# A change to a kernel

A Trainium2 kernel in Tile for eight cores. Each change is traced through the code before it is run; then its result is given, and at the end why.

## The inputs

From the reference program:

~~~python
kernel_name = 'mk_vit_tower_d1_tok_img512_a37709'
~~~

The reference program's inputs, by name, type and shape, before any split over the cores:

~~~text
x: bfloat16 [64, 256, 257, 2]
L0_tok_sqrt_eig: bfloat16 [1, 256, 257]
L0_tok_pct: bfloat16 [257, 256, 256]
L0_attn_K: bfloat16 [512, 512]
L0_attn_temperature: bfloat16 [1]
L0_attn_bias: bfloat16 [1]
L0_ffn_W: bfloat16 [7, 160, 160]
L0_ffn_b: bfloat16 [7, 160]
~~~

## The kernel

This version passes the check below.

~~~python
import ml_dtypes
import numpy as np
import concourse.bass as bass
from concourse import mybir
from concourse.libnrt import PhysicalAddress, get_dma_mask_from_physical, logical_to_physical_core_id
BF = mybir.dt.bfloat16
F32 = mybir.dt.float32
ACT = mybir.ActivationFunctionType
ALU = mybir.AluOpType
AX = mybir.AxisListType
EPS = 1e-5
NI = 8
WIN = (0, 122)
WL = 134
MAGIC = 25165824.0
def input_shard_spec():
    return {}
def rank0_target(arm):
    me = arm.pa.phys
    t = logical_to_physical_core_id(arm.logical - arm.logical % 8)
    return PhysicalAddress.from_phys(t), get_dma_mask_from_physical(me, t), arm.logical % 8
def bf16(a):
    return np.ascontiguousarray(np.asarray(a, np.float32).astype(ml_dtypes.bfloat16))
def constants():
    p = np.arange(128)
    j = np.arange(256)
    f = np.empty((4, 128, 256))
    for par in range(2):
        m = 32 * (p // 16) + 2 * (p % 16) + par
        f[par * 2] = 2 * np.cos(2 * np.pi * np.outer(m, j) / 512)
        f[par * 2 + 1] = -2 * np.sin(2 * np.pi * np.outer(m, j) / 512)
    f[0, 0] = 1
    f[1, 0] = np.cos(np.pi * j)
    ft = f.reshape(512, 256).T.copy()
    ft[:, 0] = 0
    ident = np.zeros((128, 144), np.float32)
    ident[:, 8:136] = np.eye(128)
    band = np.zeros((128, 2, WL), np.float32)
    for a in range(2):
        s = np.arange(128)[:, None] + a * 128
        t = WIN[a] + np.arange(WL)[None]
        band[:, a] = np.where((t >= s - 6) & (t < s + 6), 0.0, -10000.0)
    sel = np.zeros((128, 2, 4, 32), np.float32)
    for q in range(2):
        sel[0, q, :, q] = 1
        sel[1, q, :, 2 + q] = 1
        sel[30, q, :, 4] = 1
    parseval = np.full((128, 4), 2.0)
    parseval[0, 0:2] = 0, 1
    w16 = np.broadcast_to((16 - np.arange(16))[None, None], (128, 4, 16)).reshape(128, 64)
    i16 = np.broadcast_to(2 * np.arange(16)[None, None], (128, 16, 16)).reshape(128, 256)
    return dict(
        f=bf16(f.transpose(1, 0, 2)),
        ft=bf16(ft.reshape(2, 128, 512).transpose(1, 0, 2)),
        small=bf16(np.concatenate([ident, w16, i16, sel.reshape(128, 256), band.reshape(128, 2 * WL), parseval], 1)),
    )
def kernel(tc, ins, outs):
    nc = tc.nc
    E_ = mybir.EngineType
    with tc.manual_schedule(engines={E_.PE, E_.Activation, E_.DVE, E_.Pool}):
        body(tc, nc, ins, outs)
def body(tc, nc, ins, outs):
    x, se, pct, kk = ins["x"], ins["L0_tok_sqrt_eig"], ins["L0_tok_pct"], ins["L0_attn_K"]
    temp, bias, w, b = ins["L0_attn_temperature"], ins["L0_attn_bias"], ins["L0_ffn_W"], ins["L0_ffn_b"]
    out = outs[0]
    pid = nc.partition_id()
    groups = [list(range(8))]
    cst = {k: nc.inline_tensor(v, name="cst_" + k) for k, v in constants().items()}
    cp = tc.alloc_tile_pool(name="consts", bufs=1)
    F = cp.tile([128, 4, 256], BF, name="F")
    small = cp.tile([128, 144 + 64 + 256 + 256 + 2 * WL + 4], BF, name="small")
    G = cp.tile([128, 4, 512], BF, name="G")
    WT = cp.tile([128, 7, 160], BF, name="WT")
    WR = cp.tile([128, 7, 160], BF, name="WR")
    WBD = cp.tile([128, 5, 128], BF, name="WBD")
    L0 = cp.tile([128, 2, 160], BF, name="L0")
    W6 = cp.tile([128, 5], BF, name="W6")
    bm = cp.tile([128, 7], F32, name="bm")
    br = cp.tile([128, 7], F32, name="br")
    scal = cp.tile([128, 3], F32, name="scal")
    ones = cp.tile([1, 128], BF, name="ones")
    pw = cp.tile([128, NI, 2], F32, name="pw")
    X0 = cp.tile([128, NI, 2], F32, name="X0")
    XQ2 = cp.tile([128, NI, 2], F32, name="XQ2")
    i16m = cp.tile([128, 16], F32, name="i16m")
    sta = cp.tile([128, 3, NI, 2], F32, name="sta")
    msk = cp.tile([128, 2, 4, 2], F32, name="msk")
    yr = [cp.tile([128, 8, 512], BF, name=f"yr{i}") for i in range(2)]
    Ps = [cp.tile([128, 2, 256], BF, name=f"P{i}") for i in range(2)]
    fis = [cp.tile([128, 2, 128], BF, name=f"fi{i}") for i in range(2)]
    ident = small[:, 0:144]
    id1 = small[:, 8:136]
    w16, i16, sel = small[:, 144:208], small[:, 208:464], small[:, 464:720]
    band = small[:, 720 : 720 + 2 * WL].rearrange("p (a t) -> p a t", a=2)
    parseval = small[:, 720 + 2 * WL :]
    yh = [y[:].rearrange("p r (n a g i) -> p r n a g i", n=4, a=2, g=4) for y in yr]
    ps = tc.alloc_tile_pool(name="ps", bufs=8, space=bass.MemoryType.PSUM)
    def bank(dt=F32, shape=(128, 512)):
        return ps.tile(list(shape), dt, name="bank", tag="bank")
    def copy(i, out_, in_):
        (nc.scalar.copy if i % 2 else nc.vector.tensor_copy)(out_, in_)
    px = tc.alloc_tile_pool(name="px", bufs=2)
    pa = tc.alloc_tile_pool(name="pa", bufs=1)
    xt = pa.tile([128, 2, 64, 64], BF, name="xt")
    co = pa.tile([128, 2, 64, 64], BF, name="co")
    pc = pa.tile([128, 8, 4, 2, 256], BF, name="pc")
    ys = pa.tile([128, 8, 1024], BF, name="ys")
    sv = pa.tile([128, 2, 32], BF, name="sv")
    sv2 = pa.tile([128, 2, 32, 2], BF, name="sv2")
    svn = pa.tile([128, 2, 1], BF, name="svn")
    xn = pa.tile([128, 2, 8, 2], BF, name="xn")
    con = pa.tile([128, 2, 8], BF, name="con")
    pn = pa.tile([128, 2, 256], BF, name="pn")
    FT = pa.tile([128, 2, 512], BF, name="FT")
    Ks = pa.tile([128, 4, 512], BF, name="Ks")
    KR = pa.tile([128, 2, 2, 512], BF, name="KR")
    KF = pa.tile([128, 2, 2, 2, 256], BF, name="KF")
    HT = pa.tile([128, 2, 2, 512], BF, name="HT")
    sc = cp.tile([1, 3], BF, name="sc")
    es = pa.tile([128, 64, 2, 2], F32, name="es")
    er = pa.tile([128, 8, 16, 2], F32, name="er")
    xv = x.rearrange("n (p a) m c -> p a n (m c)", p=128)
    pv = pct.rearrange("m (p a) k -> p m a k", p=128)
    sev = se.rearrange("o (p a) m -> p (o a) m", p=128)
    nc.scalar.dma_start(out=sc[:, 0:1], in_=temp[:].unsqueeze(0))
    nc.scalar.dma_start(out=sc[:, 1:2], in_=bias[:].unsqueeze(0))
    nc.scalar.dma_start(out=sc[:, 2:3], in_=b[6:7, 2:3])
    nc.scalar.dma_start(out=small[:], in_=cst["small"][:])
    nc.sync.dma_start(out=Ks[:], in_=kk.rearrange("(a p) e -> p a e", p=128))
    nc.sync.dma_start(out=FT[:], in_=cst["ft"][:])
    nc.sync.dma_start(out=sv[:], in_=sev[:, :, bass.ds(pid * 32, 32)])
    for g in range(4):
        for a in range(2):
            nc.sync.dma_start(
                out=xt[:, a, g * 16 : (g + 1) * 16, :], in_=xv[:, a, g * 16 : (g + 1) * 16, bass.ds(pid * 64, 64)]
            )
    pv2 = pct[0:256].rearrange("(m two) (p a) k -> p two m a k", two=2, p=128)
    for g in range(8):
        for h, c in ((0, 3), (3, 1)) if g == 7 else ((0, 4),):
            nc.sync.dma_start(out=pc[:, g, h : h + c], in_=pv2[:, g % 2, bass.ds(pid * 16 + g // 2 * 4 + h, c)])
    for a in range(2):
        nc.sync.dma_start(out=xn[:, a], in_=xv.rearrange("p a n (m c) -> p a n m c", c=2)[:, a, bass.ds(pid * 8, 8), 256])
    nc.sync.dma_start(out=svn[:], in_=sev[:, :, 256:257])
    nc.sync.dma_start(out=pn[:], in_=pv[:, 256])
    Wn = pa.tile([128, 7, 160], BF, name="Wn")
    Wn2 = pa.tile([32, 7, 160], BF, name="Wn2")
    bn = pa.tile([7, 160], BF, name="bn")
    nc.sync.dma_start(out=Wn[:], in_=w.rearrange("i e d -> e i d")[0:128])
    nc.sync.dma_start(out=Wn2[:], in_=w.rearrange("i e d -> e i d")[128:160])
    nc.sync.dma_start(out=bn[:], in_=b[:])
    nc.vector.memset(ones[:], 1.0)
    nc.vector.memset(pw[:], -0.5)
    nc.gpsimd.memset(WBD[:], 0.0)
    nc.gpsimd.memset(W6[:], 0.0)
    for p in Ps + fis:
        nc.gpsimd.memset(p[:], 0.0)
    def scalars():
        t = bank()
        nc.tensor.matmul(t[:, 0:3], lhsT=ones[:], rhs=sc[:], start=True, stop=True)
        nc.vector.tensor_copy(scal[:], t[:, 0:3])
        nc.vector.tensor_scalar(scal[:, 2:3], scal[:, 2:3], 2.0, None, ALU.mult)
    def turn(t, o, src, i, half, n, idn):
        if half:
            for q in range(4):
                nc.tensor.transpose(t[32 * q : 32 * q + 32, o : o + n], src[:, i, 128:160], idn)
        else:
            nc.tensor.transpose(t[:, o : o + n], src[:, i, 0:128], idn)
    def weights_side():
        for half, dst in enumerate((WT, WR)):
            t = bank(BF, (128, 1024))
            for i in range(7):
                turn(t, i * 32, Wn2, i, half, 32, id1[0:32, 0:32])
            nc.scalar.copy(dst[:, :, 128:160], t[:, 0:224].rearrange("p (i e) -> p i e", i=7))
    def weights_blocks():
        for q in range(4):
            rows = slice(32 * q, 32 * q + 32)
            nc.gpsimd.tensor_copy(WBD[rows, :, 32 * q : 32 * q + 32], WR[rows, 1:6, 128:160])
        nc.gpsimd.tensor_scalar(W6[:, 0:1], WT[:, 6, 2:3], 2.0, None, ALU.mult)
        for q in range(4):
            rows = slice(32 * q, 32 * q + 32)
            nc.gpsimd.tensor_scalar(W6[rows, q + 1 : q + 2], WR[rows, 6, 2:3], 2.0, None, ALU.mult)
    def weights_main(half):
        t = bank(BF, (128, 1024))
        for i in range(7):
            turn(t, i * 128, Wn, i, half, 128, id1)
        nc.scalar.copy((WT, WR)[half][:, :, 0:128], t[:, 0:896].rearrange("p (i e) -> p i e", i=7))
    def weights_ends():
        t = bank()
        for p in range(2):
            nc.tensor.matmul(t[:, p * 160 : p * 160 + 160], lhsT=sel[:, p * 128 : p * 128 + 128], rhs=WT[:, 0], start=True, stop=True)
        nc.scalar.copy(L0[:], t[:, 0:320].rearrange("p (a e) -> p a e", a=2))
        biases()
    def biases():
        t = bank(BF, (128, 1024))
        nc.tensor.transpose(t[:, 0:7], bn[:, 0:128], id1[0:7, 0:7])
        for q in range(4):
            nc.tensor.transpose(t[32 * q : 32 * q + 32, 8:15], bn[:, 128:160], id1[0:7, 0:7])
        nc.scalar.copy(bm[:], t[:, 0:7])
        nc.scalar.copy(br[:], t[:, 8:15])
    def fold_key():
        for h, op in enumerate((ALU.add, ALU.subtract)):
            nc.vector.tensor_tensor(KR[:, h], Ks[:, 0:2], Ks[:, 2:4], op)
        for h, op in enumerate((ALU.add, ALU.subtract)):
            nc.vector.tensor_tensor(KF[:, :, h], KR[:, :, :, 0:256], KR[:, :, :, 256:512], op)
    def first_half(h):
        for e in range(2):
            t = bank()
            for hr in range(2):
                for d in range(2):
                    nc.tensor.matmul(
                        t[:, hr * 256 : hr * 256 + 256],
                        lhsT=KF[:, hr, h, d, e * 128 : e * 128 + 128],
                        rhs=FT[:, d, hr * 256 : hr * 256 + 256],
                        start=d == 0,
                        stop=d == 1,
                    )
            copy(e, HT[:, h, e], t[:])
    def second_half(q):
        t = bank()
        for h in range(2):
            for e in range(2):
                nc.tensor.matmul(
                    t[:, h * 256 : h * 256 + 256],
                    lhsT=HT[:, h, e, q * 128 : q * 128 + 128],
                    rhs=FT[:, e, h * 256 : h * 256 + 256],
                    start=e == 0,
                    stop=e == 1,
                )
        nc.scalar.copy(G[:, q], t[:])
    fold_key()
    first_half(0)
    first_half(1)
    scalars()
    nc.gpsimd.tensor_scalar(i16m[:], i16[:, 0:16], MAGIC, None, ALU.add)
    nc.gpsimd.tensor_scalar(band, band, scal[:, 0:1], None, ALU.mult)
    nc.vector.tensor_copy(sv2[:], sv[:].unsqueeze(3).to_broadcast([128, 2, 32, 2]))
    for g in range(4):
        for a in range(2):
            sl = slice(g * 16, g * 16 + 16)
            nc.vector.tensor_tensor(
                co[:, a, sl],
                xt[:, a, sl],
                sv2[:, a].rearrange("p m c -> p (m c)").unsqueeze(1).to_broadcast([128, 16, 64]),
                ALU.mult,
            )
    yw = ys[:].rearrange("p s (n a h c i) -> p (s n) a h c i", n=8, a=2, h=2, c=2)
    pend, last = [], [None, None]
    tq = bank()
    def add_squares():
        for g, kt, sq in pend[:2]:
            for mi in range(4):
                for c in range(2):
                    o = kt * 128 + 64 * (g == mi == 0)
                    nc.tensor.matmul(
                        tq[:, o : o + 64],
                        lhsT=id1,
                        rhs=sq[:, mi * 128 : mi * 128 + 128].rearrange("p (n c) -> p n c", c=2)[:, :, c],
                        start=g == kt == mi == c == 0,
                        stop=(g, kt, mi, c) == (7, 1, 3, 1),
                        skip_group_check=True,
                    )
        del pend[:2]
    def square(g, pieces):
        for kt in range(2):
            sq = pa.tile([128, 512], BF, name="sq", bufs=8)
            for lo, hi, ts in pieces:
                nc.scalar.activation(sq[:, lo * 128 : hi * 128], ts[kt][:, lo * 128 : hi * 128], ACT.Square)
            if g > 1 and g % 2:
                nc.vector.tensor_tensor(sq[:], sq[:], last[kt][:], ALU.add)
            if g < 2 or g % 2:
                pend.append((g, kt, sq))
            last[kt] = sq
    before = None
    for g in range(8):
        i0 = g // 2 * 4
        if g in (4, 5, 7):
            add_squares()
        pieces = []
        for lo, hi in ((0, 3), (3, 4)) if g == 7 else ((0, 4),):
            ts = [bank(), bank()]
            pieces.append((lo, hi, ts))
            for kt in range(2):
                for mi in range(lo, hi):
                    m = 2 * (i0 + mi) + g % 2
                    for a in range(2):
                        nc.tensor.matmul(
                            ts[kt][:, mi * 128 : mi * 128 + 128],
                            lhsT=pc[:, g, mi, a, kt * 128 : kt * 128 + 128],
                            rhs=co[:, a, :, 2 * m : 2 * m + 2],
                            start=a == 0,
                            stop=a == 1,
                        )
            for kt in range(2):
                copy(
                    g + kt,
                    yw[:, :, kt, g % 2, :, i0 + lo : i0 + hi],
                    ts[kt][:, lo * 128 : hi * 128].rearrange("p (m n c) -> p n c m", m=hi - lo, c=2),
                )
        if before:
            square(g - 1, before)
        before = pieces
    square(7, before)
    add_squares()
    second_half(0)
    second_half(1)
    weights_side()
    weights_main(0)
    add_squares()
    nc.vector.tensor_copy(es[:], tq[:, 0:256].rearrange("p (k h m) -> p m k h", k=2, h=2))
    nc.vector.tensor_scalar(con[:, 0], xn[:, 0, :, 0], svn[:, 0], None, ALU.mult)
    nc.vector.tensor_scalar(con[:, 1], xn[:, 1, :, 0], svn[:, 1], None, ALU.mult)
    tn = bank()
    for kt in range(2):
        for a in range(2):
            nc.tensor.matmul(
                tn[:, kt * 8 : kt * 8 + 8], lhsT=pn[:, a, kt * 128 : kt * 128 + 128], rhs=con[:, a], start=a == 0, stop=a == 1
            )
    second_half(2)
    second_half(3)
    weights_main(1)
    weights_ends()
    cc1 = tc.collective(replica_groups=groups, shared_outs=[yr[0][:], yr[1][:], er[:]], sems=3)
    cc = cc1.__enter__()
    incs = [0, 0, 0]
    def exchange_half(h):
        incs[h] = cc.remote_dma_broadcast_einops(
            yr[h][:], ys[:, :, h * 512 : h * 512 + 512], remote_sem=cc.sems[h], rearrange="R P S F -> S P R F"
        )
    exchange_half(0)
    incs[2] = cc.remote_dma_broadcast_einops(
        er[:].rearrange("p r i h -> p r (i h)"),
        es[:].rearrange("p (s n) k h -> p s (n k h)", s=8),
        remote_sem=cc.sems[2],
        rearrange="R P S F -> S P R F",
    )
    exchange_half(1)
    cc.wait_inc(cc.sems[0], incs[0], acquire=[yr[0][:]])
    cc.wait_inc(cc.sems[2], incs[2], acquire=[er[:]])
    nyq = pa.tile([128, NI, 2], BF, name="nyq")
    nc.vector.tensor_copy(nyq[:], tn[:, 0:16].rearrange("p (a n) -> p n a", a=2))
    nc.vector.tensor_tensor(XQ2[:], nyq[:], nyq[:], ALU.mult)
    nc.vector.tensor_scalar(XQ2[:], XQ2[:], EPS, None, ALU.add)
    def swap_mean(h):
        sl = slice(h * 4, h * 4 + 4)
        nc.vector.tensor_copy(X0[:, sl], yh[h][:, 0, :, :, 0, 0])
        nc.vector.memset(yh[h][:, 0, :, :, 0, 0], 0.0)
        nc.vector.tensor_copy(yh[h][:, 0, :, :, 1, 0], nyq[:, sl])
    S = [dict() for _ in range(NI)]
    def rsqrt_rows(sl):
        nc.gpsimd.tensor_tensor(sta[:, 1, sl], sta[:, 0, sl], pw[:, 0 : len(range(NI)[sl])], ALU.pow)
        nc.gpsimd.tensor_tensor(sta[:, 2, sl], sta[:, 0, sl], sta[:, 1, sl], ALU.mult)
    def stats():
        nc.vector.memset(er[:, 0, :, 1], 0.0)
        nc.vector.tensor_tensor(er[:, :, :, 0], er[:, :, :, 0], er[:, :, :, 1], ALU.add)
        nc.vector.tensor_reduce(sta[:, 1].rearrange("p n a -> p (n a)"), er[:, :, :, 0].rearrange("p r i -> p i r"), AX.X, ALU.add)
        nc.vector.scalar_tensor_tensor(sta[:, 0], sta[:, 1], 2.0, XQ2[:], ALU.mult, ALU.add)
        rsqrt_rows(slice(0, 1))
    def scale_x(n):
        d = S[n]
        Xn = cp.tile([128, 2, 512], BF, name="Xn", bufs=3)
        d["Xn"] = Xn
        for a in range(2):
            nc.vector.tensor_scalar(
                Xn[:, a].rearrange("p (g r i) -> p r g i", g=4, r=8), yh[n // 4][:, :, n % 4, a], sta[:, 1, n, a : a + 1], None, ALU.mult
            )
    def transpose_x(n):
        d = S[n]
        t = bank(BF, (128, 1024))
        XT = px.tile([128, 4, 256], BF, name="XT")
        d["XT"] = XT
        for q in range(4):
            for a in range(2):
                nc.tensor.transpose(
                    t[:, q * 256 + a * 128 : q * 256 + a * 128 + 128], d["Xn"][:, a, q * 128 : q * 128 + 128], id1
                )
        nc.vector.tensor_copy(XT[:].rearrange("p q s -> p (q s)"), t[:])
    stats()
    swap_mean(0)
    scale_x(0)
    rsqrt_rows(slice(1, 2))
    scale_x(1)
    transpose_x(0)
    transpose_x(1)
    weights_blocks()
    rsqrt_rows(slice(2, NI))
    nc.vector.memset(F[:, 0, 0:1], 0.0)
    nc.sync.dma_start(out=F[:], in_=cst["f"][:])
    cc.wait_inc(cc.sems[1], incs[1], acquire=[yr[1][:]])
    swap_mean(1)
    cc1.__exit__(None, None, None)
    pa.release()
    pr = tc.alloc_tile_pool(name="pr", bufs=1)
    rb = pr.tile([128, 7, NI, 1024], BF, name="rb")
    rp = pr.tile([128, 7, 2, 256], BF, name="rp")
    ob = pr.tile([128, 4, 2, 512], BF, name="ob")
    obs = (ob[:], yr[0][:].rearrange("p (n a) j -> p n a j", n=4))
    def rows_of(n):
        return obs[n // 4][:, n % 4]
    pt = pr.tile([128, 2, 256], BF, name="pt")
    inp = pr.tile([128, 256], BF, name="inp")
    pb = tc.alloc_tile_pool(name="pb", bufs=2)
    p1 = tc.alloc_tile_pool(name="p1", bufs=1)
    coll = tc.collective(replica_groups=groups, shared_outs=[rb[:], rp[:]], sems=NI + 2)
    cc2 = coll.__enter__()
    def key(n, h):
        d = S[n]
        if h == 0:
            d["KY"] = pb.tile([128, 4, 256], BF, name="KY", bufs=1)
        KY = d["KY"]
        if True:
            t = bank()
            for e in range(2):
                for q in range(4):
                    nc.tensor.matmul(
                        t[:, e * 256 : e * 256 + 256],
                        lhsT=G[:, q, (h * 2 + e) * 128 : (h * 2 + e) * 128 + 128],
                        rhs=d["XT"][:, q],
                        start=q == 0,
                        stop=q == 3,
                    )
            nc.scalar.copy(KY[:, h * 2 : h * 2 + 2].rearrange("p e s -> p (e s)"), t[:])
    def logits(n):
        d = S[n]
        t = bank()
        tl = t[:, 0 : 2 * WL].rearrange("p (a t) -> p a t", a=2)
        for a in range(2):
            for q in range(4):
                nc.tensor.matmul(
                    tl[:, a],
                    lhsT=d["KY"][:, q, a * 128 : a * 128 + 128],
                    rhs=d["XT"][:, q, WIN[a] : WIN[a] + WL],
                    start=q == 0,
                    stop=q == 3,
                )
        T = p1.tile([128, 2, WL], F32, name="T")
        nc.scalar.activation(T[:], tl, ACT.Tanh, bias=scal[:, 1:2])
        T2 = T
        nc.vector.scalar_tensor_tensor(
            T2[:].rearrange("p a t -> p (a t)"),
            T[:].rearrange("p a t -> p (a t)"),
            scal[:, 0:1],
            band.rearrange("p a t -> p (a t)"),
            ALU.mult,
            ALU.add,
        )
        mx = pb.tile([128, 5, 2], F32, name="mx", bufs=3)
        nc.vector.tensor_reduce(mx[:, 0], T2[:], AX.X, ALU.max, negate=True)
        d["mx"], d["T2"] = mx, T2
    def softmax(n):
        d = S[n]
        mx = d["mx"]
        for a in range(2):
            nc.scalar.activation(
                Ps[n % 2][:, a, WIN[a] : WIN[a] + WL], d["T2"][:, a], ACT.Exp, bias=mx[:, 0, a : a + 1], accum_out=mx[:, 1, a : a + 1]
            )
    def transpose_p(n):
        d = S[n]
        mx = d["mx"]
        nc.vector.tensor_tensor(mx[:, 2], mx[:, 1], sta[:, 2, n], ALU.mult)
        nc.vector.reciprocal(mx[:, 3], mx[:, 1])
        nc.vector.scalar_tensor_tensor(mx[:, 4], mx[:, 1], EPS, mx[:, 1], ALU.mult, ALU.mult)
        t = bank(BF, (128, 1024))
        for a in range(2):
            for k in range(2):
                nc.tensor.transpose(
                    t[:, k * 256 + a * 128 : k * 256 + a * 128 + 128], Ps[n % 2][:, a, k * 128 : k * 128 + 128], id1
                )
        PT = pb.tile([128, 2, 136], BF, name="PT")
        d["PT"] = PT
        for k in range(2):
            nc.vector.scalar_tensor_tensor(
                PT[:, k],
                ident[:, 8 - 8 * k : 144 - 8 * k],
                d["mx"][:, 2, k : k + 1],
                t[:, k * 376 : k * 376 + 136],
                ALU.mult,
                ALU.add,
            )
    def mix(n):
        d = S[n]
        d["mix"] = []
        for h in range(2):
            t = bank()
            for e in range(2):
                q = h * 2 + e
                for k in range(2):
                    nc.tensor.matmul(
                        t[:, e * 256 + k * 120 : e * 256 + k * 120 + 136],
                        lhsT=d["Xn"][:, k, q * 128 : q * 128 + 128],
                        rhs=d["PT"][:, k],
                        start=k == 0,
                        stop=k == 1,
                        skip_group_check=True,
                    )
            d["mix"].append(t)
    def mix_out(n):
        d = S[n]
        d["Z"] = Z = pb.tile([128, 4, 256], BF, name="Z", bufs=1)
        for h, t in enumerate(d["mix"]):
            (nc.scalar.copy)(
                Z[:, h * 2 : h * 2 + 2].rearrange("p e s -> p (e s)"), t[:]
            )
    def mix_squares(n):
        d = S[n]
        d["lv"] = pb.tile([128, 11, 2], F32, name="lv", bufs=3)
        d["Zq"] = Zq = p1.tile([128, 4, 256], BF, name="Zq")
        nc.vector.tensor_tensor(Zq[:], d["Z"][:], d["Z"][:], ALU.mult)
    def irfft(n):
        d = S[n]
        d["h"] = [bank(), bank()]
        for h in range(2):
            for a in range(2):
                for c in range(2):
                    q = h * 2 + c
                    nc.tensor.matmul(
                        d["h"][a][:, h * 256 : h * 256 + 256],
                        lhsT=d["Z"][:, q, a * 128 : a * 128 + 128],
                        rhs=F[:, q],
                        start=c == 0,
                        stop=c == 1,
                    )
    def irfft_var(n):
        d = S[n]
        mx, lv = d["mx"], d["lv"]
        t = bank()
        for a in range(2):
            for q in range(4):
                nc.tensor.matmul(
                    t[:, a : a + 1],
                    lhsT=d["Zq"][:, q, a * 128 : a * 128 + 128],
                    rhs=parseval[:, q : q + 1],
                    start=q == 0,
                    stop=q == 3,
                )
        nc.vector.tensor_tensor(lv[:, 1], t[:, 0:2], mx[:, 4], ALU.add)
    def irfft_rstd(n):
        lv = S[n]["lv"]
        nc.gpsimd.tensor_tensor(lv[:, 2], lv[:, 1], pw[:, 0], ALU.pow)
        nc.gpsimd.tensor_tensor(lv[:, 3], lv[:, 2], S[n]["mx"][:, 3], ALU.add)
        threshold(n)
    def norm_scale(n):
        d = S[n]
        lv = d["lv"]
        d["E"] = E = p1.tile([128, 2, 256], F32, name="E", bufs=2)
        d["O"] = O = p1.tile([128, 2, 256], F32, name="O", bufs=2)
        def piece(a, h, sl, on_act=True):
            th = d["h"][a][:, h * 256 : h * 256 + 256][:, sl]
            o = (E, O)[h][:, a, sl]
            scale, mean = lv[:, 3, a : a + 1], X0[:, n, a : a + 1]
            if on_act and h:
                nc.scalar.activation(o, th, ACT.Identity, scale=scale)
            elif on_act:
                nc.scalar.activation(o, th, ACT.Identity, bias=mean, scale=scale)
            elif h:
                nc.vector.tensor_scalar(o, th, scale, None, ALU.mult)
            else:
                nc.vector.tensor_scalar(o, th, scale, mean, ALU.mult, ALU.add)
        if n < NI - 1:
            return [
                lambda on_act=True, a=a, h=h: piece(a, h, slice(0, 256), on_act) for a in range(2) for h in range(2)
            ]
        lo, hi = slice(0, 128), slice(128, 256)
        for h in range(2):
            for a in range(2):
                piece(a, h, lo, a == 0)
        return [lambda a=a, h=h: piece(a, h, hi) for a in range(2) for h in range(2)]
    def threshold(n):
        lv = S[n]["lv"]
        e = nc.gpsimd
        e.tensor_tensor(lv[:, 4], lv[:, 1], lv[:, 2], ALU.mult)
        e.tensor_tensor(lv[:, 5], lv[:, 4], S[n]["mx"][:, 3], ALU.mult)
        e.tensor_scalar(lv[:, 7], lv[:, 5], 1.0, 0.5, ALU.add, ALU.mult)
        e.tensor_tensor(lv[:, 6], lv[:, 7], X0[:, n], ALU.add)
    def norm(n):
        d = S[n]
        d["U"] = U = p1.tile([128, 2, 128], F32, name="U", bufs=2)
        (nc.vector if n == NI - 1 else nc.gpsimd).tensor_tensor(U[:], d["E"][:, :, 0:128], d["O"][:, :, 0:128], ALU.add)
    def norm_low(n):
        nc.gpsimd.tensor_tensor(rows_of(n)[:, :, 0:256], S[n]["E"][:], S[n]["O"][:], ALU.add)
    def norm_rest(n):
        nc.gpsimd.tensor_tensor(rows_of(n)[:, :, 256:512], S[n]["E"][:], S[n]["O"][:], ALU.subtract)
        send_image(n)
    def digits(*ns):
        run(zip(*(digit_steps(n) for n in ns)))
    def run(turns):
        for steps in turns:
            for step in steps:
                step()
    def digit_steps(n):
        lv, U = S[n]["lv"], S[n]["U"]
        cm = p1.tile([128, 2, 64], BF, name="cm", bufs=2)
        nb = pb.tile([128, 2, 8], F32, name="nb")
        fi = fis[n // 4][:, :, n % 4 * 32 : n % 4 * 32 + 5]
        v = nc.vector
        compare = [
            lambda a=a: v.scalar_tensor_tensor(
                cm[:, a], U[:, a, 64:128], lv[:, 6, a : a + 1], w16, ALU.is_gt, ALU.mult
            )
            for a in range(2)
        ]
        return compare + [
            lambda: v.reciprocal(lv[:, 8], lv[:, 7]),
            lambda: v.tensor_reduce(nb[:, 0], cm[:].rearrange("p a (i t) -> p (a i) t", t=16), AX.X, ALU.max),
            lambda: v.tensor_tensor(lv[:, 9], U[:, :, 29], X0[:, n], ALU.subtract),
            lambda: v.tensor_scalar(nb[:, 1], nb[:, 0], -1.0, 16.0, ALU.mult, ALU.add),
            lambda: v.tensor_tensor(lv[:, 10], U[:, :, 0], U[:, :, 1], ALU.min),
            lambda: v.scalar_tensor_tensor(fi[:, :, 4], lv[:, 9], 0.5, lv[:, 8], ALU.mult, ALU.mult),
            lambda: v.scalar_tensor_tensor(
                fi[:, :, 0:4],
                nb[:, 0].rearrange("p (a i) -> p a i", a=2),
                0.0,
                nb[:, 1].rearrange("p (a i) -> p a i", a=2),
                ALU.is_gt,
                ALU.mult,
            ),
            lambda: v.tensor_tensor(lv[:, 10], lv[:, 10], lv[:, 6], ALU.is_lt),
            lambda: v.tensor_scalar(msk[:, n // 4, n % 4], lv[:, 10], -64.0, MAGIC, ALU.mult, ALU.add),
        ]
    def features(g):
        t = bank(BF, (128, 1024))
        for a in range(2):
            nc.tensor.transpose(t[:, a * 128 : a * 128 + 128], fis[g][:, a], id1)
        nc.scalar.copy(inp[:], t[:, 0:256])
    def relu(on_act, o, t, bv):
        if on_act:
            nc.scalar.activation(o, t, ACT.Relu, bias=bv)
        else:
            nc.vector.tensor_scalar(o, t, bv, 0.0, ALU.add, ALU.max)
    def ffn_first(g, st, act):
        A = fp[0].tile([128, 4, 512], BF, name="A", tag="A")
        R = fp[0].tile([128, 512], BF, name="R", tag="R")
        ts = [bank() for _ in range(4)]
        tr = bank()
        for p in range(2):
            for j in range(4):
                nc.tensor.matmul(
                    ts[j][:, p * 256 : p * 256 + 256],
                    lhsT=L0[32 * j : 32 * j + 5, p, 0:128],
                    rhs=inp[32 * j : 32 * j + 5],
                    start=True,
                    stop=True,
                    tile_position=(32 * j, 0),
                )
        for p in range(2):
            for j in range(4):
                nc.tensor.matmul(
                    tr[32 * j : 32 * j + 32, p * 256 : p * 256 + 256],
                    lhsT=L0[32 * j : 32 * j + 5, p, 128:160],
                    rhs=inp[32 * j : 32 * j + 5],
                    start=True,
                    stop=True,
                    tile_position=(32 * j, 32 * j),
                )
        for j in range(4):
            relu(j in act, A[:, j], ts[j][:], bm[:, 0:1])
        relu(4 in act, R[:], tr[:], br[:, 0:1])
        st["A"], st["R"] = A, R
    def ffn_mid(g, st, i):
        A, R = st["A"], st["R"]
        A2 = fp[0].tile([128, 4, 512], BF, name="A", tag="A")
        R2 = fp[0].tile([128, 512], BF, name="R", tag="R")
        ts = [bank() for _ in range(4)]
        def main(j):
            nc.tensor.matmul(ts[j][:], lhsT=WT[:, i + 1, 0:128], rhs=A[:, j], start=j < 3, stop=j == 3)
        for j in range(3):
            main(j)
        for j in range(4):
            nc.tensor.matmul(
                ts[j][:],
                lhsT=WR[32 * j : 32 * j + 32, i + 1, 0:128],
                rhs=R[32 * j : 32 * j + 32],
                start=j == 3,
                stop=j < 3,
                tile_position=(32 * j, 0),
            )
        tr = bank()
        nc.tensor.matmul(tr[:], lhsT=WBD[:, i], rhs=R[:], start=True, stop=False, skip_group_check=True)
        for j in range(4):
            nc.tensor.matmul(
                tr[32 * j : 32 * j + 32],
                lhsT=WT[:, i + 1, 128:160],
                rhs=A[:, j],
                start=False,
                stop=True,
                skip_group_check=True,
                tile_position=(0, 32 * j),
            )
        main(3)
        st["A"], st["R"] = A2, R2
        return [
            lambda on_act, j=j: relu(on_act, A2[:, j], ts[j][:], bm[:, i + 1 : i + 2]) for j in range(4)
        ] + [lambda on_act: relu(on_act, R2[:], tr[:], br[:, i + 1 : i + 2])]
    def ffn_last(g, st):
        A, R = st["A"], st["R"]
        t = bank()
        for j in range(4):
            for q in range(4):
                nc.tensor.matmul(
                    t[:, j * 4 + q % 2 * 2 + q // 2 : j * 4 + q % 2 * 2 + q // 2 + 1],
                    lhsT=A[:, j, q * 128 : q * 128 + 128],
                    rhs=W6[:, 0:1],
                    start=j == 0 and q == 0,
                    stop=False,
                    skip_group_check=True,
                )
        for q in range(4):
            nc.tensor.matmul(
                t[:, 0:16].rearrange("p (j b) -> p j b", b=4)[:, :, q % 2 * 2 + q // 2],
                lhsT=R[:, q * 128 : q * 128 + 128],
                rhs=W6[:, 1:5],
                start=False,
                stop=q == 3,
                skip_group_check=True,
            )
        rs = fp[0].tile([128, 2, 16], F32, name="rs", bufs=1)
        nc.vector.tensor_scalar(rs[:, 0], t[:, 0:16], scal[:, 2:3], 0.0, ALU.add, ALU.max)
        nc.vector.scalar_tensor_tensor(
            rs[:, 1].rearrange("p (m q) -> p m q", q=2),
            rs[:, 0].rearrange("p (m q) -> p m q", q=2),
            30.0,
            msk[:, g].rearrange("p j a -> p (j a)").unsqueeze(2).to_broadcast([128, 8, 2]),
            ALU.min,
            ALU.add,
        )
        oh = fp[0].tile([128, 16, 16], BF, name="oh", bufs=1)
        nc.vector.tensor_tensor(
            oh[:],
            i16m[:].unsqueeze(1).to_broadcast([128, 16, 16]),
            rs[:, 1].unsqueeze(2).to_broadcast([128, 16, 16]),
            ALU.is_equal,
        )
        nc.vector.scalar_tensor_tensor(
            pt[:, g].rearrange("p (m j) -> p m j", j=32),
            oh[:].rearrange("p (m q) i -> p m (q i)", q=2),
            2.0,
            obs[g][:, :, :, 128:160].rearrange("p n a j -> p (n a) j"),
            ALU.mult,
            ALU.add,
        )
    ov = out.rearrange("(r i) (a p) j -> i p r a j", i=NI, p=128)
    op = out.rearrange("(r g i) (a p) j -> g p r (i a) j", g=2, i=4, p=128)
    def send(sem, dst_of, src, got):
        for arm in tc.SwitchCoreId([mybir.EngineType.Pool], n=128):
            dst, mask, rank = rank0_target(arm)
            if rank:
                cc2.remote_dma(
                    dst_of(rank - 1), src, remote_sem=sem, pid=dst.pnc, routing_id=dst.rid, dma_engine_mask=mask
                )
            else:
                cc2.wait_entry_barrier(synchronizes=[])
                total = 0
                for r in range(1, 8):
                    ph = logical_to_physical_core_id(arm.logical + r)
                    total += get_dma_mask_from_physical(ph, dst.phys).bit_count()
                cc2.wait_inc(sem, total, acquire=[got])
    def send_image(n):
        send(cc2.sems[n], lambda r: rb[:, r, n], rows_of(n).rearrange("p a j -> p (a j)"), rb[:, :, n])
        for arm in tc.SwitchCoreId([mybir.EngineType.SP], n=128):
            if arm.logical % 8 == 0:
                nc.sync.dma_start(out=ov[n, :, 0], in_=rows_of(n))
                for r in range(7):
                    nc.sync.dma_start(out=ov[n, :, r + 1], in_=rb[:, r, n].rearrange("p (a j) -> p a j", a=2))
    def send_patch(g):
        send(cc2.sems[NI + g], lambda r: rp[:, r, g], pt[:, g], rp[:, :, g])
        for arm in tc.SwitchCoreId([mybir.EngineType.SP], n=128):
            if arm.logical % 8 == 0:
                for r in range(8):
                    src = pt[:, g] if r == 0 else rp[:, r - 1, g]
                    nc.sync.dma_start(out=op[g, :, r, :, 128:160], in_=src.rearrange("p (m j) -> p m j", j=32))
    fp = [tc.alloc_tile_pool(name="pf", bufs=3)]
    mid, tail = (0, 2), (0, 2, 3)
    def outs_of(thunks, act):
        for j in (0, 1, 2, 4, 3):
            thunks[j](j in act)
    key(0, 0)
    key(0, 1)
    g0 = {}
    for n in range(NI - 1):
        logits(n)
        if n == 6:
            m0 = ffn_mid(0, g0, 0)
        if n >= 1:
            mix_out(n - 1)
        softmax(n)
        if n >= 1:
            mix_squares(n - 1)
        if n + 2 < NI:
            scale_x(n + 2)
        if n == 6:
            outs_of(m0, mid)
        key(n + 1, 0)
        pieces = []
        if n >= 1:
            irfft(n - 1)
            irfft_var(n - 1)
            irfft_rstd(n - 1)
            pieces = norm_scale(n - 1)
        if n >= 2:
            norm_rest(n - 2)
        transpose_p(n)
        if n == 5:
            digits(3)
        for f in pieces[:1]:
            f()
        key(n + 1, 1)
        steps = list(zip(digit_steps(n - 2))) if n >= 2 and n != 5 else []
        run(steps[:3])
        for f in pieces[3:]:
            f(False)
        for f in pieces[1:3]:
            f()
        if n + 2 < NI:
            transpose_x(n + 2)
        if n >= 1:
            norm(n - 1)
            norm_low(n - 1)
        if n == 6:
            outs_of(ffn_mid(0, g0, 1), mid)
        mix(n)
        if n == 5:
            features(0)
            ffn_first(0, g0, mid)
        run(steps[3:])
    logits(7)
    m2 = ffn_mid(0, g0, 2)
    mix_out(6)
    softmax(7)
    m2[1](False)
    m2[0](True)
    m2[2](True)
    m2[4](True)
    irfft(6)
    transpose_p(7)
    m2[3](False)
    mix_squares(6)
    mix(7)
    irfft_var(6)
    norm_rest(5)
    irfft_rstd(6)
    mix_out(7)
    m3 = ffn_mid(0, g0, 3)
    digits(5)
    for f in norm_scale(6):
        f()
    mix_squares(7)
    m3[1](False)
    irfft_var(7)
    irfft_rstd(7)
    irfft(7)
    m3[3](False)
    m3[0](True)
    norm(6)
    rest7 = norm_scale(7)
    m3[2](True)
    m3[4](True)
    norm(7)
    digits(7, 6)
    norm_low(6)
    norm_rest(6)
    m4 = ffn_mid(0, g0, 4)
    m4[0](True)
    m4[2](True)
    features(1)
    m4[1](False)
    m4[3](False)
    m4[4](True)
    for f in rest7:
        f()
    norm_low(7)
    norm_rest(7)
    g1 = {}
    ffn_first(1, g1, tail)
    outs_of(ffn_mid(1, g1, 0), tail)
    ffn_last(0, g0)
    send_patch(0)
    for i in range(1, 5):
        outs_of(ffn_mid(1, g1, i), tail)
    ffn_last(1, g1)
    send_patch(1)
    coll.__exit__(None, None, None)
    for p in (fp[0], p1, pb, pr, px, ps, cp):
        p.release()
~~~

## The check

Each version is built for the chip and then run in the instruction-level simulator with its race detector on. The run must end, and the outputs must be finite and agree with the reference within bounds. A version can fail by a data race, a semaphore race, a deadlock, NaN or inf, wrong values, a read of memory that it has not written, or a refusal by the build. The simulator fills memory that was never written with NaN and refuses most reads of bytes that still belong to an earlier tile. Tile gives a tile its slot at its first write; tiles of one tag take their slots in the order in which the code first writes them, while other ready work may be reordered; a deadlock over slots is found when the kernel is built.

## Change 1, to the kernel above

~~~diff
--- before.py
+++ after.py
@@ -84,7 +84,7 @@
     XQ2 = cp.tile([128, NI, 2], F32, name="XQ2")
     i16m = cp.tile([128, 16], F32, name="i16m")
     sta = cp.tile([128, 3, NI, 2], F32, name="sta")
-    msk = cp.tile([128, 2, 4, 2], F32, name="msk")
+    msk = cp.tile([128, NI, 2], F32, name="msk")
     yr = [cp.tile([128, 8, 512], BF, name=f"yr{i}") for i in range(2)]
     Ps = [cp.tile([128, 2, 256], BF, name=f"P{i}") for i in range(2)]
     fis = [cp.tile([128, 2, 128], BF, name=f"fi{i}") for i in range(2)]
@@ -391,16 +391,18 @@
     pa.release()
     pr = tc.alloc_tile_pool(name="pr", bufs=1)
     rb = pr.tile([128, 7, NI, 1024], BF, name="rb")
-    rp = pr.tile([128, 7, 2, 256], BF, name="rp")
+    rp = pr.tile([128, 7, NI * 64], BF, name="rp")
     ob = pr.tile([128, 4, 2, 512], BF, name="ob")
     obs = (ob[:], yr[0][:].rearrange("p (n a) j -> p n a j", n=4))
     def rows_of(n):
         return obs[n // 4][:, n % 4]
-    pt = pr.tile([128, 2, 256], BF, name="pt")
+    pt = pr.tile([128, NI * 64], BF, name="pt")
     inp = pr.tile([128, 256], BF, name="inp")
+    parts = ((0, 4), (4, 2), (6, 2))
+    pairs = [yr[1][:, 2 * i : 2 * i + 2] for i in range(4)]
     pb = tc.alloc_tile_pool(name="pb", bufs=2)
     p1 = tc.alloc_tile_pool(name="p1", bufs=1)
-    coll = tc.collective(replica_groups=groups, shared_outs=[rb[:], rp[:]], sems=NI + 2)
+    coll = tc.collective(replica_groups=groups, shared_outs=[rb[:], rp[:]], sems=NI + len(parts))
     cc2 = coll.__enter__()
     def key(n, h):
         d = S[n]
@@ -614,13 +616,17 @@
                 ALU.mult,
             ),
             lambda: v.tensor_tensor(lv[:, 10], lv[:, 10], lv[:, 6], ALU.is_lt),
-            lambda: v.tensor_scalar(msk[:, n // 4, n % 4], lv[:, 10], -64.0, MAGIC, ALU.mult, ALU.add),
+            lambda: v.tensor_scalar(msk[:, n], lv[:, 10], -64.0, MAGIC, ALU.mult, ALU.add),
         ]
     def features(g):
+        n, c = parts[g]
+        m = 32 * c
         t = bank(BF, (128, 1024))
         for a in range(2):
-            nc.tensor.transpose(t[:, a * 128 : a * 128 + 128], fis[g][:, a], id1)
-        nc.scalar.copy(inp[:], t[:, 0:256])
+            nc.tensor.transpose(
+                t[0:m, a * 128 : a * 128 + 128], fis[n // 4][:, a, n % 4 * 32 : n % 4 * 32 + m], id1
+            )
+        nc.scalar.copy(inp[0:m], t[0:m, 0:256])
     def relu(on_act, o, t, bv):
         if on_act:
             nc.scalar.activation(o, t, ACT.Relu, bias=bv)
@@ -690,10 +696,74 @@
         return [
             lambda on_act, j=j: relu(on_act, A2[:, j], ts[j][:], bm[:, i + 1 : i + 2]) for j in range(4)
         ] + [lambda on_act: relu(on_act, R2[:], tr[:], br[:, i + 1 : i + 2])]
+    def pair_first(g, st):
+        st["A"], st["s"] = pairs[g * 2 - 2], pairs[g * 2 - 1]
+        st["R"] = R = fp[0].tile([128, 256], BF, name="Rp", bufs=4)
+        ts = [bank() for _ in range(2)]
+        tr = bank()
+        for p in range(2):
+            for j in range(2):
+                k = 2 * j + p
+                w_, f = L0[32 * j : 32 * j + 5, p], inp[32 * j : 32 * j + 5]
+                nc.tensor.matmul(
+                    ts[j][:, p * 256 : p * 256 + 256],
+                    lhsT=w_[:, 0:128],
+                    rhs=f,
+                    start=True,
+                    stop=True,
+                    tile_position=(32 * j, 0),
+                )
+                nc.tensor.matmul(
+                    tr[32 * k : 32 * k + 32, 0:256],
+                    lhsT=w_[:, 128:160],
+                    rhs=f,
+                    start=True,
+                    stop=True,
+                    tile_position=(32 * j, 32 * k),
+                )
+        return pair_out(st["A"], R, ts, tr, 0)
+    def pair_out(A, R, ts, tr, i):
+        return [lambda on_act, j=j: relu(on_act, A[:, j], ts[j][:], bm[:, i : i + 1]) for j in range(2)] + [
+            lambda on_act: relu(on_act, R[:], tr[:, 0:256], br[:, i : i + 1])
+        ]
+    def pair_mid(g, st, i):
+        A, R = st["A"], st["R"]
+        A2 = st["s"]
+        R2 = fp[0].tile([128, 256], BF, name="Rp", bufs=4)
+        ts = [bank() for _ in range(2)]
+        tr = bank()
+        for j in range(2):
+            nc.tensor.matmul(
+                ts[j][:], lhsT=WT[:, i + 1, 0:128], rhs=A[:, j], start=True, stop=False, skip_group_check=True
+            )
+        for k in range(4):
+            nc.tensor.matmul(
+                ts[k // 2][:, k % 2 * 256 : k % 2 * 256 + 256],
+                lhsT=WR[32 * k : 32 * k + 32, i + 1, 0:128],
+                rhs=R[32 * k : 32 * k + 32],
+                start=False,
+                stop=True,
+                skip_group_check=True,
+                tile_position=(32 * k, 0),
+            )
+        nc.tensor.matmul(tr[:, 0:256], lhsT=WBD[:, i], rhs=R[:], start=True, stop=False, skip_group_check=True)
+        for k in range(4):
+            nc.tensor.matmul(
+                tr[32 * k : 32 * k + 32, 0:256],
+                lhsT=WT[:, i + 1, 128:160],
+                rhs=A[:, k // 2, k % 2 * 256 : k % 2 * 256 + 256],
+                start=False,
+                stop=True,
+                skip_group_check=True,
+                tile_position=(0, 32 * k),
+            )
+        st["A"], st["s"], st["R"] = A2, A, R2
+        return pair_out(A2, R2, ts, tr, i + 1)
     def ffn_last(g, st):
+        n, c = parts[g]
         A, R = st["A"], st["R"]
         t = bank()
-        for j in range(4):
+        for j in range(c):
             for q in range(4):
                 nc.tensor.matmul(
                     t[:, j * 4 + q % 2 * 2 + q // 2 : j * 4 + q % 2 * 2 + q // 2 + 1],
@@ -703,42 +773,44 @@
                     stop=False,
                     skip_group_check=True,
                 )
-        for q in range(4):
+        for q in range(c):
+            o = t[:, 0 : c * 4].rearrange("p (j a b) -> p j a b", a=2, b=2)[:, :, q % 2]
+            r = W6[:, 1:5]
+            if c == 4:
+                o = o[:, :, q // 2]
+            else:
+                r = r.rearrange("p (j b) -> p j b", b=2)
             nc.tensor.matmul(
-                t[:, 0:16].rearrange("p (j b) -> p j b", b=4)[:, :, q % 2 * 2 + q // 2],
-                lhsT=R[:, q * 128 : q * 128 + 128],
-                rhs=W6[:, 1:5],
-                start=False,
-                stop=q == 3,
-                skip_group_check=True,
-            )
+                o, lhsT=R[:, q * 128 : q * 128 + 128], rhs=r, start=False, stop=q == c - 1, skip_group_check=True
+            )
+        m = 4 * c
         rs = fp[0].tile([128, 2, 16], F32, name="rs", bufs=1)
-        nc.vector.tensor_scalar(rs[:, 0], t[:, 0:16], scal[:, 2:3], 0.0, ALU.add, ALU.max)
+        nc.vector.tensor_scalar(rs[:, 0, 0:m], t[:, 0:m], scal[:, 2:3], 0.0, ALU.add, ALU.max)
         nc.vector.scalar_tensor_tensor(
-            rs[:, 1].rearrange("p (m q) -> p m q", q=2),
-            rs[:, 0].rearrange("p (m q) -> p m q", q=2),
+            rs[:, 1, 0:m].rearrange("p (m q) -> p m q", q=2),
+            rs[:, 0, 0:m].rearrange("p (m q) -> p m q", q=2),
             30.0,
-            msk[:, g].rearrange("p j a -> p (j a)").unsqueeze(2).to_broadcast([128, 8, 2]),
+            msk[:, n : n + c].rearrange("p j a -> p (j a)").unsqueeze(2).to_broadcast([128, 2 * c, 2]),
             ALU.min,
             ALU.add,
         )
         oh = fp[0].tile([128, 16, 16], BF, name="oh", bufs=1)
         nc.vector.tensor_tensor(
-            oh[:],
-            i16m[:].unsqueeze(1).to_broadcast([128, 16, 16]),
-            rs[:, 1].unsqueeze(2).to_broadcast([128, 16, 16]),
+            oh[:, 0:m],
+            i16m[:].unsqueeze(1).to_broadcast([128, m, 16]),
+            rs[:, 1, 0:m].unsqueeze(2).to_broadcast([128, m, 16]),
             ALU.is_equal,
         )
         nc.vector.scalar_tensor_tensor(
-            pt[:, g].rearrange("p (m j) -> p m j", j=32),
-            oh[:].rearrange("p (m q) i -> p m (q i)", q=2),
+            pt[:, n * 64 : (n + c) * 64].rearrange("p (m j) -> p m j", j=32),
+            oh[:, 0:m].rearrange("p (m q) i -> p m (q i)", q=2),
             2.0,
-            obs[g][:, :, :, 128:160].rearrange("p n a j -> p (n a) j"),
+            obs[n // 4][:, n % 4 : n % 4 + c, :, 128:160].rearrange("p n a j -> p (n a) j"),
             ALU.mult,
             ALU.add,
         )
     ov = out.rearrange("(r i) (a p) j -> i p r a j", i=NI, p=128)
-    op = out.rearrange("(r g i) (a p) j -> g p r (i a) j", g=2, i=4, p=128)
+    op = out.rearrange("(r i) (a p) j -> p r (i a) j", i=NI, p=128)
     def send(sem, dst_of, src, got):
         for arm in tc.SwitchCoreId([mybir.EngineType.Pool], n=128):
             dst, mask, rank = rank0_target(arm)
@@ -761,20 +833,28 @@
                 for r in range(7):
                     nc.sync.dma_start(out=ov[n, :, r + 1], in_=rb[:, r, n].rearrange("p (a j) -> p a j", a=2))
     def send_patch(g):
-        send(cc2.sems[NI + g], lambda r: rp[:, r, g], pt[:, g], rp[:, :, g])
+        n, c = parts[g]
+        sl = slice(n * 64, (n + c) * 64)
+        send(cc2.sems[NI + g], lambda r: rp[:, r, sl], pt[:, sl], rp[:, :, sl])
         for arm in tc.SwitchCoreId([mybir.EngineType.SP], n=128):
             if arm.logical % 8 == 0:
                 for r in range(8):
-                    src = pt[:, g] if r == 0 else rp[:, r - 1, g]
-                    nc.sync.dma_start(out=op[g, :, r, :, 128:160], in_=src.rearrange("p (m j) -> p m j", j=32))
-    fp = [tc.alloc_tile_pool(name="pf", bufs=3)]
-    mid, tail = (0, 2), (0, 2, 3)
+                    src = pt[:, sl] if r == 0 else rp[:, r - 1, sl]
+                    nc.sync.dma_start(
+                        out=op[:, r, n * 2 : (n + c) * 2, 128:160], in_=src.rearrange("p (m j) -> p m j", j=32)
+                    )
+    fp = [tc.alloc_tile_pool(name="pf", bufs=2)]
+    mid = (0, 2)
     def outs_of(thunks, act):
         for j in (0, 1, 2, 4, 3):
             thunks[j](j in act)
+    def pair_outs(thunks):
+        thunks[0](True)
+        thunks[1](False)
+        thunks[2](True)
     key(0, 0)
     key(0, 1)
-    g0 = {}
+    g0, g1, g2 = {}, {}, {}
     for n in range(NI - 1):
         logits(n)
         if n == 6:
@@ -844,6 +924,7 @@
         f()
     mix_squares(7)
     m3[1](False)
+    features(1)
     irfft_var(7)
     irfft_rstd(7)
     irfft(7)
@@ -855,28 +936,33 @@
     m3[4](True)
     norm(7)
     digits(7, 6)
+    f1 = pair_first(1, g1)
     norm_low(6)
     norm_rest(6)
     m4 = ffn_mid(0, g0, 4)
+    pair_outs(f1)
     m4[0](True)
     m4[2](True)
-    features(1)
+    features(2)
     m4[1](False)
     m4[3](False)
     m4[4](True)
+    f2 = pair_first(2, g2)
+    pair_outs(f2)
     for f in rest7:
         f()
     norm_low(7)
     norm_rest(7)
-    g1 = {}
-    ffn_first(1, g1, tail)
-    outs_of(ffn_mid(1, g1, 0), tail)
-    ffn_last(0, g0)
-    send_patch(0)
-    for i in range(1, 5):
-        outs_of(ffn_mid(1, g1, i), tail)
+    for i in range(5):
+        pair_outs(pair_mid(1, g1, i))
+        if i == 1:
+            ffn_last(0, g0)
+            send_patch(0)
+        pair_outs(pair_mid(2, g2, i))
     ffn_last(1, g1)
+    ffn_last(2, g2)
     send_patch(1)
+    send_patch(2)
     coll.__exit__(None, None, None)
     for p in (fp[0], p1, pb, pr, px, ps, cp):
         p.release()
~~~

### Trace

1. Diff in order.
- `msk` becomes `[128, NI, 2]` F32, the same bytes, indexed by image.
- `rp` and `pt` become flat `NI * 64` columns. `parts = ((0,4),(4,2),(6,2))`. `pairs` are four `[128,2,512]` views of `yr[1]`. The second collective has 11 semaphores.
- `digit_steps` writes `msk[:, n]`.
- `features` transposes `32*c` columns of `fis` into `inp[0:m]`.
- `pair_first`, `pair_out` and `pair_mid` are new: two A banks and one R bank per layer, tag `Rp` with 4 slots.
- `ffn_last` is sized by `c`.
- `op`, `send_patch` and semaphore `NI + g` now cover three parts. Pool `pf` goes to 2 buffers.
- The tail is reordered: `features(1)` after `m3[1]`, `pair_first(1)` before m4, `features(2)` and `pair_first(2)` after it, then interleaved `pair_mid` layers.

2. `msk`, `pt` and `rp`. Images 0 to 7 each write `msk[:, n]`. `ffn_last(1)` reads `msk[:, 4:6]` and `ffn_last(2)` reads `msk[:, 6:8]`. Image 4's digits run at loop trip n=6, image 5's in `digits(5)`, and 6 and 7 in `digits(7, 6)`. All come before the last layers. `pt` columns are 0:256, 256:384 and 384:512, each written by its own `ffn_last` and sent afterwards. Receives use the same slices of `rp`, with semaphores 8, 9 and 10 of 11. is narrowed: see below

3. Is `inp` overwritten too early? `features(1)` writes `inp[0:64]` from `fis[1][:, a, 0:64]`, after `digits(5)`. `ffn_first(0)` read the old contents at n=5. `pair_first(1)` reads rows 0:5 and 32:37 before `features(2)` is emitted. `features(2)` then reads columns 64:128, filled by `digits(7, 6)`. The transpose output is `t[0:64, 128 columns]`, which matches 64 input columns. Every write is ordered by Tile through `inp`.

4. Are the `yr[1]` views free? The last reader of `yh[1]` is `scale_x(7)` in trip n=5, with `X0` taken in `swap_mean(1)`. Output rows for images 4 to 7 use `yr[0]`, not `yr[1]`. Part 1 alternates `pairs[0]`/`pairs[1]` and part 2 `pairs[2]`/`pairs[3]`, so a layer never writes its own input. First writes of `pairs[0]` and `pairs[2]` are the relus of `pair_first`, those of `pairs[1]` and `pairs[3]` the relus of `pair_mid`, each covering the full `[128,512]` per j.

5. `pair_first` PSUM. For j=0: `ts[0]` columns 0:256 at p=0 and 256:512 at p=1, both from row tile 0. For j=1: `ts[1]` from row tile 32. Each bank therefore sees one row tile. In `tr`, k = 2j+p gives quadrants 0 and 1 from row tile 0 and quadrants 2 and 3 from row tile 32. Different row tiles meet one bank, but in separate quadrants, and `start=True` clears only its own quadrant. The Trainium skill's PSUM page says measured collisions are per bank and quadrant, which `tr` avoids.

6. Bank slots around m4. Live at `m4 = ffn_mid(0, g0, 4)`: two `irfft(7)` banks and three f1 banks, leaving three for `ts[0..2]`. `ts[3]` and `tr` wait on f1 releases. `pair_outs(f1)` depends only on f1's matmuls and precedes m4's relus on ScalarE and VectorE, so PE stalls and then continues. `features(2)` makes 2+5+1 = 8; m4's relus and the copy free banks before f2 needs three. No cycle. Tag `A` with two slots holds one input and one output, and the next layer's output waits on reads already queued. `Rp`: four slots for two parts, two live each; closed.

7. `pair_mid` accumulation, main banks. First `ts[j]` gets `lhsT=WT[:, i + 1, 0:128], rhs=A[:, j], start=True`, 512 columns, all quadrants. Then:
`ts[k // 2][:, k % 2 * 256 : k % 2 * 256 + 256]` with `lhsT=WR[32 * k : 32 * k + 32, ...]` and `tile_position=(32 * k, 0)`.
By hand:
- k=0: `ts[0]` columns 0:256, row tile 0.
- k=1: `ts[0]` columns 256:512, row tile 32.
- k=2: `ts[1]` columns 0:256, row tile 64.
- k=3: `ts[1]` columns 256:512, row tile 96.
The output spans all 128 partitions, so k=0 and k=1 share bank `ts[0]` in all four quadrants and differ only in columns.
Question: what separates them? They are consecutive on TensorE, with no wait: k=1 reads `R`, the same operand k=0 already waited for, and writes a PSUM tile whose last writer is also TensorE. The Trainium skill's TensorE page says matmuls at different row groups run concurrently, starting about 4 ns apart; ordered completion does not stop the overlap. A 256-column matmul lasts far longer than 4 ns.

8. Do disjoint columns save it? The Trainium skill's PSUM page states that two TensorE writes from different row tiles of one tiling mode into one bank and quadrant raise the collision error at four or more fp32 columns per matmul; here it is 256, and separating them falls to software. Tile gives two TensorE instructions only queue order within a tensor, which is insufficient across row tiles of one tiling mode in one bank and quadrant; a PSUM tile for each row tile would separate them. The four-image layer in `ffn_mid` meets that: row tile `32 * j` goes to its own `ts[j]`. Its side output takes `WBD` as one full-row matmul, so row tiles never share a quadrant there either. The new loop puts row tiles 0 and 32 into `ts[0]`, and 64 and 96 into `ts[1]`. The question stays open in the faulty direction.

9. `pair_mid`'s `tr`. `WBD` is full height and writes all quadrants with `start=True`. Then column tiles `(0, 32 * k)` with K=128 add into separate quadrants from one row position. The arithmetic fits: `A[:, k // 2, k % 2 * 256 ...]` is image j, half p, matching k = 2j+p.

10. `ffn_last` with c=2. A writes column `j*4 + a*2 + p`. For R, `o` is `[128, j, b]` at fixed a, with index `j*4 + a*2 + b`, and `r` is `W6[:, 1:5]` as (j b), column 1+2j+b, matching quadrant k. Shapes 2×2 agree on both sides, and `stop` falls at q=1. The values fit.

11. Space. `pf` drops one buffer of A (4096 bytes) and R (1024 bytes), and adds four `Rp` of 512 bytes. Use per partition shrinks.

12. Weighing. Indices, slots, sends and layouts hold, and the arithmetic would be right if the row-tile writes were separated. The fault met first is in `pair_mid(1, g1, 0)`: the k=0 and k=1 matmuls, adjacent on TensorE, write one bank from different row tiles with only queue order between them, and it recurs in every later `pair_mid`. Nothing printed depends on timing to expose it. The forecast is a PSUM bank conflict reported as a race.

Verdict before the run: it fails with a data race (chance of passing: 12 in 100).

### Result

The version failed with a data race.

~~~text
concourse.bass_interp.WorkerRaceCondition: Worker process crashed during simulation: 1 (exit code 1), 2 (exit code 1), 3 (exit code 1), 4 (exit code 1), 5 (exit code 1), 6 (exit code 1), 7 (exit code 1), 8 (exit code 1)
Worker 1 raised bass_rust.PsumBankConflict: PSUM bank conflict (core 0): PE WRITE(bank_4117) and the earlier PE WRITE(bank_4117) both use PSUM bank 6, partitions 0-31, and nothing orders them: the earlier instruction is PE instruction #1816 and engine PE is only synchronized with PE instructions through #1794. PSUM collision: two Tensor Engine matmuls from different row tiles (stationary operands at SBUF partitions 0 and 32, tiling mode 32x128) write the same PSUM bank quadrant (partitions 0-127 and 0-127) without ordering. The PE array runs different row tiles of one tiling mode concurrently; [cut]
Prior Instruction I-4122 :  PE Matmult out=[dt.float32@bank_4117_set:[[512, 128], [1, 256]]] in=[dt.bfloat16@Rp_3501_set:[[256, 32], [1, 256]], dt.bfloat16@WR_110_set+160:[[1120, 32], [1, 128]]] start_tensor_calc=False stop_tensor_calc=True tile_size=(32, 128) tile_position=(0, 0) ldweights=False  layer=timed_kernel
Current Instruction I-4123 :  PE Matmult out=[dt.float32@bank_4117_set+256:[[512, 128], [1, 256]]] in=[dt.bfloat16@Rp_3501_set+8192:[[256, 32], [1, 256]], dt.bfloat16@WR_110_set+36000:[[1120, 32], [1, 128]]] start_tensor_calc=False stop_tensor_calc=True tile_size=(32, 128) tile_position=(32, 0) ldweights=False  update:S[PE_88]+=4 layer=timed_kernel
Prior Instruction Traceback:
File "kernel.py", line 61, in kernel
body(tc, nc, ins, outs)
File "kernel.py", line 957, in body
pair_outs(pair_mid(1, g1, i))
File "kernel.py", line 740, in pair_mid
nc.tensor.matmul(
Current Instruction Traceback:
File 
~~~

## Trying a fix

Steps 7 and 8 found this. PE instructions I-4122 and I-4123 are k=0 and k=1 of `pair_mid(1, g1, 0)`: row tiles 0 and 32 write columns 0:256 and 256:512 of bank_4117. A repair must give each `ts[j]` one row tile, so R stores image j in quadrant j, halves in columns.

~~~diff
--- before.py
+++ after.py
@@ -699,10 +699,9 @@
     def pair_first(g, st):
         st["A"], st["s"] = pairs[g * 2 - 2], pairs[g * 2 - 1]
-        st["R"] = R = fp[0].tile([128, 256], BF, name="Rp", bufs=4)
+        st["R"] = R = fp[0].tile([64, 512], BF, name="Rp", bufs=4)
         ts = [bank() for _ in range(2)]
         tr = bank()
         for p in range(2):
             for j in range(2):
-                k = 2 * j + p
                 w_, f = L0[32 * j : 32 * j + 5, p], inp[32 * j : 32 * j + 5]
                 nc.tensor.matmul(
@@ -715,20 +714,20 @@
                 )
                 nc.tensor.matmul(
-                    tr[32 * k : 32 * k + 32, 0:256],
+                    tr[32 * j : 32 * j + 32, p * 256 : p * 256 + 256],
                     lhsT=w_[:, 128:160],
                     rhs=f,
                     start=True,
                     stop=True,
-                    tile_position=(32 * j, 32 * k),
+                    tile_position=(32 * j, 32 * j),
                 )
         return pair_out(st["A"], R, ts, tr, 0)
     def pair_out(A, R, ts, tr, i):
         return [lambda on_act, j=j: relu(on_act, A[:, j], ts[j][:], bm[:, i : i + 1]) for j in range(2)] + [
-            lambda on_act: relu(on_act, R[:], tr[:, 0:256], br[:, i : i + 1])
+            lambda on_act: relu(on_act, R[:], tr[0:64], br[0:64, i : i + 1])
         ]
     def pair_mid(g, st, i):
         A, R = st["A"], st["R"]
         A2 = st["s"]
-        R2 = fp[0].tile([128, 256], BF, name="Rp", bufs=4)
+        R2 = fp[0].tile([64, 512], BF, name="Rp", bufs=4)
         ts = [bank() for _ in range(2)]
         tr = bank()
@@ -737,24 +736,26 @@
                 ts[j][:], lhsT=WT[:, i + 1, 0:128], rhs=A[:, j], start=True, stop=False, skip_group_check=True
             )
-        for k in range(4):
+        for j in range(2):
             nc.tensor.matmul(
-                ts[k // 2][:, k % 2 * 256 : k % 2 * 256 + 256],
-                lhsT=WR[32 * k : 32 * k + 32, i + 1, 0:128],
-                rhs=R[32 * k : 32 * k + 32],
+                ts[j][:],
+                lhsT=WR[32 * j : 32 * j + 32, i + 1, 0:128],
+                rhs=R[32 * j : 32 * j + 32],
                 start=False,
                 stop=True,
                 skip_group_check=True,
-                tile_position=(32 * k, 0),
-            )
-        nc.tensor.matmul(tr[:, 0:256], lhsT=WBD[:, i], rhs=R[:], start=True, stop=False, skip_group_check=True)
-        for k in range(4):
+                tile_position=(32 * j, 0),
+            )
+        nc.tensor.matmul(
+            tr[0:64], lhsT=WBD[0:64, i, 0:64], rhs=R[:], start=True, stop=False, skip_group_check=True
+        )
+        for j in range(2):
             nc.tensor.matmul(
-                tr[32 * k : 32 * k + 32, 0:256],
+                tr[32 * j : 32 * j + 32],
                 lhsT=WT[:, i + 1, 128:160],
-                rhs=A[:, k // 2, k % 2 * 256 : k % 2 * 256 + 256],
+                rhs=A[:, j],
                 start=False,
                 stop=True,
                 skip_group_check=True,
-                tile_position=(0, 32 * k),
+                tile_position=(0, 32 * j),
             )
         st["A"], st["s"], st["R"] = A2, A, R2
@@ -774,13 +775,12 @@
                     skip_group_check=True,
                 )
-        for q in range(c):
-            o = t[:, 0 : c * 4].rearrange("p (j a b) -> p j a b", a=2, b=2)[:, :, q % 2]
-            r = W6[:, 1:5]
-            if c == 4:
-                o = o[:, :, q // 2]
-            else:
-                r = r.rearrange("p (j b) -> p j b", b=2)
+        for q in range(4):
             nc.tensor.matmul(
-                o, lhsT=R[:, q * 128 : q * 128 + 128], rhs=r, start=False, stop=q == c - 1, skip_group_check=True
+                t[:, 0 : c * 4].rearrange("p (j b) -> p j b", b=4)[:, :, q % 2 * 2 + q // 2],
+                lhsT=R[0 : 32 * c, q * 128 : q * 128 + 128],
+                rhs=W6[0 : 32 * c, 1 : c + 1],
+                start=False,
+                stop=q == 3,
+                skip_group_check=True,
             )
         m = 4 * c
~~~

Row tile 0 now writes only `ts[0]` and row tile 32 only `ts[1]`, as in `ffn_mid`; `WBD[0:64, i, 0:64]` covers both side quadrants. Bank counts stay. Four `Rp` slots take 4096 bytes per partition against the 5120 that `pf` gave up. New risks are the 64-row matmuls in `tr` and `ffn_last`, and a fault in the reordered tail that the early stop hid. The index arithmetic matches the four-image path, so passing is likely. Chance of passing: 82 in 100.

The patched version passed the check.

The pass confirms that `pair_mid` now gives `ts[0]` and `ts[1]` one 32-row tile each; the patched version was not run on a chip. The patch cures the fault and gives up the four-quadrant packing: `R` fills 64 partitions by 512 columns. So the try's "A repair must give each `ts[j]` one row tile, so R stores image j in quadrant j" is too strict: a main bank for each of the four row tiles, five banks per layer with `tr` instead of three, would also have separated them and kept the packing. "Row tile 0 now writes only `ts[0]`" fits the 32-row matmuls of `pair_mid`; in `pair_first` row tile 0 also writes `tr`, quadrant 0.

## Why change 1 failed

The deciding rule comes from the Trainium skill's PSUM page: different row tiles of one tiling mode must not write one bank and quadrant without ordering, and disjoint columns do not help. Before the change, `ffn_mid` sent row tile `32 * j` to its own `ts[j]`. A chip would be harmed: that page measured error 1004 at four or more fp32 columns per matmul.

The trace in hindsight. Steps 7 and 8 decided it, and step 12 places it in the first `pair_mid(1, g1, 0)`.

Step 6's account of the banks around m4 holds. m4 takes five banks, and the two `irfft(7)` banks stay until `rest7`, so the `features(2)` bank makes 8; f2's three come from m4's five and that copy, whose releases are all emitted before f2. The patched version keeps these counts and passed.

The message names `pair_mid`, not `pair_first`, which agrees with step 5. The collision ended the failing run before the values of steps 9 and 10 could be compared. The patched version passed with another layout of `R`, so it does not test those two steps' column arithmetic for `R` as written.

To carry over. When a change packs row-tiled matmuls into fewer PSUM banks, list for each bank and quadrant the row positions of one tiling mode that write it: two different ones with only TensorE queue order between them collide, even in disjoint columns.
